# A change to a kernel

A Trainium2 kernel in Tile for eight cores. Each change is traced through the code before it is run; then its result is given, and at the end why.

## The inputs

From the reference program:

~~~python
kernel_name = 'mk_prb_d1_jaxref_r4_c44b06'
~~~

The reference program's inputs, by name, type and shape, before any split over the cores:

~~~text
L0_attn_x: bfloat16 [2, 2048, 256]
L0_attn_W_Q: bfloat16 [16, 64, 256]
L0_attn_b_Q: bfloat16 [16, 64]
L0_attn_W_K: bfloat16 [16, 64, 256]
L0_attn_b_K: bfloat16 [16, 64]
L0_attn_W_V: bfloat16 [16, 64, 256]
L0_attn_b_V: bfloat16 [16, 64]
L0_attn_W_O: bfloat16 [16, 256, 64]
L0_attn_b_O: bfloat16 [256]
L0_ffn_router_weight: bfloat16 [32, 256]
L0_ffn_e_score_correction_bias: bfloat16 [32]
L0_ffn_gate_up_proj: bfloat16 [32, 256, 256]
L0_ffn_down_proj: bfloat16 [32, 256, 128]
L0_ffn_shared_gate: bfloat16 [512, 256]
L0_ffn_shared_up: bfloat16 [512, 256]
L0_ffn_shared_down: bfloat16 [256, 512]
~~~

## The kernel

This version passes the check below.

~~~python
import numpy as np
import ml_dtypes
import concourse.bass as bass
import concourse.tile as tile
from concourse import mybir
from concourse.kernels.custom_comms.mesh import (
    tile_mesh_allgather_device,
    tile_mesh_alltoall_device,
    tile_mesh_reducescatter_device,
)
BF = mybir.dt.bfloat16
F32 = mybir.dt.float32
I32 = mybir.dt.int32
ALU = mybir.AluOpType
ACTF = mybir.ActivationFunctionType
AX = mybir.AxisListType
GROUPS = [list(range(8))]
ROW = 288
ONES2 = float(np.array([0x3F803F80], np.uint32).view(np.float32)[0])
def input_shard_spec():
    heads = ("core_b", "hbm")
    every = ("core_a", "core_b", "hbm")
    return {
        "L0_attn_W_Q": (heads, None, None),
        "L0_attn_W_K": (heads, None, None),
        "L0_attn_W_V": (heads, None, None),
        "L0_attn_b_Q": (heads, None),
        "L0_attn_b_K": (heads, None),
        "L0_ffn_gate_up_proj": (every, None, None),
        "L0_ffn_down_proj": (every, None, None),
    }
def _consts():
    bf = ml_dtypes.bfloat16
    p = np.arange(128)
    ident = np.eye(128)
    same = (p[:, None] // 64) == (p[None, :] // 64)
    tri = (same & (p[:, None] <= p[None, :])).astype(np.float32)
    e = p // 32
    pre = ((e[:, None] == e[None, :]) & (p[:, None] < p[None, :])).astype(np.float32)
    alle = (e[:, None] == e[None, :]).astype(np.float32)
    cbf = np.stack([ident, tri, pre, alle], axis=1).astype(bf)
    j = (p % 32) // 8
    r = p % 8
    base = r * 8 + j * 2
    cf = np.zeros((128, 28), np.float32)
    cf[:, 0] = base
    cf[:, 1] = base + 1
    cf[:, 2] = 4096 + p
    cf[:, 4:20] = (np.arange(16)[None, :] % 4) * 128 + p[:, None]
    for k in range(4):
        cf[:, 20 + k] = e == k
        cf[:, 24 + k] = -1.0 * (e == k)
    return cbf, cf
def kernel(tc: tile.TileContext, ins: dict, outs: list) -> None:
    nc = tc.nc
    out = outs[0]
    x = ins["L0_attn_x"]
    cbf_np, cf_np = _consts()
    cbf_d = nc.inline_tensor(cbf_np, name="cbf_const")
    cf_d = nc.inline_tensor(cf_np, name="cf_const")
    tab_mine = nc.dram_tensor("tab_mine", [512, ROW], BF)
    tab_all = nc.dram_tensor("tab_all", [4096, ROW], BF)
    part_d = nc.dram_tensor("part_d", [4096 + 128, 256], BF)
    rout_d = nc.dram_tensor("rout_d", [512, 256], BF)
    from contextlib import ExitStack
    ctx = ExitStack()
    sb = ctx.enter_context(tc.sbuf_pool(name="sb", bufs=1))
    wk = ctx.enter_context(tc.sbuf_pool(name="wk", bufs=2))
    pp = ctx.enter_context(tc.psum_pool(name="pp", bufs=1))
    ET = mybir.EngineType
    def ps_s():
        return pp.tile([128, 2, 512], F32, name="ps_s", tag="s", bufs=2)
    def ps_st(dt=F32, n=512):
        return pp.tile([128, n], dt, name="ps_st", tag="st", bufs=2)
    def ps_mi(dt=F32, n=512):
        return pp.tile([128, n], dt, name="ps_mi", tag="mi", bufs=1)
    with ctx, nc.allow_non_contiguous_dma(reason="small loads"), tc.manual_schedule(
        engines={ET.PE, ET.Activation, ET.DVE, ET.Pool, ET.SP}
    ):
        def load_T(eng, name, src, rows, cols):
            t = sb.tile([128, cols // 128, rows], BF, name=name)
            eng.dma_start_transpose(out=t[:], in_=src)
            return t
        pid = nc.sync.partition_id()
        xf = x.rearrange("b t d -> (b t) d")
        xt = []
        for c in range(4):
            t = sb.tile([128, 4, 256], BF, name=f"xt{c}")
            nc.sync.dma_start(
                out=t[:],
                in_=xf[bass.ds(pid // 4 * 2048 + c * 512, 512), :].rearrange("(t p) d -> p t d", p=128),
            )
            xt.append(t)
        wkT = load_T(nc.scalar, "wkT", ins["L0_attn_W_K"].rearrange("h k d -> (h k) d"), 256, 256)
        wqT = load_T(nc.scalar, "wqT", ins["L0_attn_W_Q"].rearrange("h k d -> (h k) d"), 256, 256)
        wvT = load_T(nc.scalar, "wvT", ins["L0_attn_W_V"].rearrange("h k d -> (h k) d"), 256, 256)
        cb = sb.tile([128, 4, 128], BF, name="cb")
        nc.gpsimd.dma_start(out=cb[:], in_=cbf_d[:, :, :])
        ident, tri, pre_m, alle = cb[:, 0, :], cb[:, 1, :], cb[:, 2, :], cb[:, 3, :]
        bqk = sb.tile([128, 4], BF, name="bqk")
        nc.gpsimd.dma_start(out=bqk[:, 2:4], in_=ins["L0_attn_b_K"].rearrange("(a h) k -> (h k) a", a=2))
        nc.gpsimd.dma_start(out=bqk[:, 0:2], in_=ins["L0_attn_b_Q"].rearrange("(a h) k -> (h k) a", a=2))
        pidg = nc.gpsimd.partition_id()
        xo = sb.tile([128, 4, 256], BF, name="xo")
        for b in range(2):
            nc.sync.dma_start(
                out=xo[b * 64:(b + 1) * 64, :, :],
                in_=x[b, :, :].rearrange("(j r p) d -> r p j d", r=8, p=64)[bass.ds(pid, 1), :, :, :].rearrange("r p j d -> (r p) j d"),
            )
        cf = sb.tile([128, 28], F32, name="cf")
        nc.sync.dma_start(out=cf[:], in_=cf_d[:, :])
        eb = sb.tile([128, 32], BF, name="eb")
        nc.sync.dma_start(out=eb[:], in_=ins["L0_ffn_e_score_correction_bias"][:].unsqueeze(0).broadcast_to([128, 32]))
        rwT = load_T(nc.sync, "rwT", ins["L0_ffn_router_weight"][:, :], 32, 256)
        wo_n = sb.tile([128, 2, 16, 64], BF, name="wo_n")
        for dt_ in range(2):
            nc.sync.dma_start(
                out=wo_n[:, dt_, :, :],
                in_=ins["L0_attn_W_O"][:, dt_ * 128:(dt_ + 1) * 128, :].rearrange("h d k -> d h k"),
            )
        sgT = load_T(nc.sync, "sgT", ins["L0_ffn_shared_gate"][:, :], 512, 256)
        suT = load_T(nc.sync, "suT", ins["L0_ffn_shared_up"][:, :], 512, 256)
        sdT = load_T(nc.sync, "sdT", ins["L0_ffn_shared_down"][:, :], 256, 512)
        guT = load_T(nc.sync, "guT", ins["L0_ffn_gate_up_proj"].rearrange("e o h -> (e o) h"), 1024, 256)
        dnT = load_T(nc.sync, "dnT", ins["L0_ffn_down_proj"].rearrange("e h i -> (e h) i"), 1024, 128)
        woT = sb.tile([128, 8, 256], BF, name="woT")
        for dt_ in range(2):
            nc.sync.dma_start_transpose(
                out=woT[:, :, dt_ * 128:(dt_ + 1) * 128],
                in_=wo_n[:, dt_, :, :].rearrange("p h k -> p (h k)"),
            )
        bv = sb.tile([128, 8], BF, name="bv")
        nc.sync.dma_start(out=bv[:], in_=ins["L0_attn_b_V"].rearrange("(a h) k -> (h k) a", a=8))
        bo = sb.tile([128, 256], BF, name="bo")
        nc.sync.dma_start(out=bo[:], in_=ins["L0_attn_b_O"][:].unsqueeze(0).broadcast_to([128, 256]))
        wz = sb.tile([128, 512], BF, name="wz")
        nc.gpsimd.memset(wz[:], 0.0)
        def warm_pe(n, w=512):
            for _ in range(n):
                ps = ps_s()
                for k in range(2):
                    nc.tensor.matmul(out=ps[:, k, 0:w], lhsT=wz[:, 0:128], rhs=wz[:, 0:w], start=True, stop=True)
        warm_pe(10)
        QA = [sb.tile([128, 2048], BF, name=f"QA{h}") for h in range(4)]
        KA = [sb.tile([128, 2048], BF, name=f"KA{h}") for h in range(4)]
        V = sb.tile([128, 16, 4, 65], BF, name="V")
        for h in range(4):
            lo = (1 - h % 2) * 64
            nc.vector.memset(QA[h][lo:lo + 64, :].bitcast(F32), 0.0)
            nc.gpsimd.memset(KA[h][lo:lo + 64, :].bitcast(F32), ONES2)
        mcols = [sb.tile([128, 128], BF, name=f"mcol{k}") for k in range(6)]
        for t in mcols:
            nc.gpsimd.memset(t[:], 0.0)
        nc.gpsimd.memset(V[:, :, :, 64:65], 1.0)
        zt = sb.tile([128, 256], BF, name="zt")
        nc.gpsimd.memset(zt[:], 0.0)
        nc.sync.dma_start(
            out=part_d[:, :].rearrange("(n p) c -> p n c", p=128),
            in_=zt[:].unsqueeze(1).broadcast_to([128, 33, 256]),
        )
        iota5 = sb.tile([128, 512], F32, name="iota5")
        nc.gpsimd.iota(iota5[:], [[1, 512]], base=0, channel_multiplier=0, allow_small_or_imprecise_dtypes=True)
        warm = sb.tile([128, 1], F32, name="warm")
        nc.vector.memset(warm[:], 1.0)
        eps = sb.tile([128, 1], F32, name="eps")
        nc.vector.memset(eps[:], 1e-5)
        nc.scalar.activation(out=warm[:], in_=warm[:], func=ACTF.Sqrt)
        bqf = sb.tile([128, 4], F32, name="bqf")
        bq8 = sb.tile([128, 2], F32, name="bq8")
        nc.gpsimd.tensor_copy(out=bqf[:], in_=bqk[:])
        nc.gpsimd.tensor_scalar(out=bq8[:], in0=bqf[:, 0:2], scalar1=0.125, scalar2=None, op0=ALU.mult)
        def ln_stats(src, nm):
            st = wk.tile([128, 4, 6], F32, name=f"st_{nm}", tag="lnst")
            mv = sb.tile([128, 4, 2], F32, name=f"mv_{nm}")
            for i in range(4):
                nc.vector.bn_stats(out=st[:, i, :], in_=src[:, i, :])
            for i in range(4):
                nc.vector.bn_aggr(out=mv[:, i, :], in_=st[:, i, :])
            rs = sb.tile([128, 4], F32, name=f"rs_{nm}")
            nc.scalar.activation(out=rs[:], in_=mv[:, :, 1], func=ACTF.Sqrt, bias=eps[:, 0:1])
            return mv, rs
        xnT = [sb.tile([128, 2, 512], BF, name=f"xnT{c}") for c in range(4)]
        def ln_chunk(c, mv, rs):
            nc.vector.reciprocal(out=rs[:], in_=rs[:])
            xn = wk.tile([128, 4, 256], BF, name="xn")
            for i in (3, 0, 1, 2):
                (nc.gpsimd if i == 3 else nc.vector).tensor_scalar(
                    out=xn[:, i, :], in0=xt[c][:, i, :], scalar1=mv[:, i, 0:1], scalar2=rs[:, i:i + 1],
                    op0=ALU.subtract, op1=ALU.mult,
                )
            pt = ps_st(BF, 1024)
            for dt_ in range(2):
                for i in range(4):
                    nc.tensor.transpose(
                        out=pt[:, dt_ * 512 + i * 128: dt_ * 512 + (i + 1) * 128],
                        in_=xn[:, i, dt_ * 128:(dt_ + 1) * 128], identity=ident,
                    )
            return pt
        def kq_mm(ps, wT, c, pr):
            for dt_ in range(2):
                nc.tensor.matmul(
                    out=ps, lhsT=wT[:, dt_, pr * 128:(pr + 1) * 128], rhs=xnT[c][:, dt_, :],
                    start=dt_ == 0, stop=dt_ == 1,
                )
        def k_evac(ps, c, pr):
            for par in range(2):
                rows = slice(par * 64, par * 64 + 64)
                nc.scalar.activation(
                    out=KA[2 * pr + par][rows, c * 512:(c + 1) * 512], in_=ps[rows], func=ACTF.Identity,
                    bias=bqf[rows, 2 + pr:3 + pr], scale=1.0,
                )
        def q_evac(ps, c, pr):
            for par in range(2):
                rows = slice(par * 64, par * 64 + 64)
                nc.scalar.activation(
                    out=QA[2 * pr + par][rows, c * 512:(c + 1) * 512], in_=ps[rows], func=ACTF.Identity,
                    bias=bq8[rows, pr:pr + 1], scale=0.125,
                )
        def k_pair(c, pr):
            ps = ps_mi()
            kq_mm(ps[:], wkT, c, pr)
            k_evac(ps[:], c, pr)
        def q_pair(c, pr):
            ps = ps_mi()
            kq_mm(ps[:], wqT, c, pr)
            q_evac(ps[:], c, pr)
        def v_half(c, hf, ps):
            for k in range(2):
                i = hf * 2 + k
                for dt_ in range(2):
                    nc.tensor.matmul(
                        out=ps[:, k * 256:(k + 1) * 256], lhsT=xnT[c][:, dt_, i * 128:(i + 1) * 128],
                        rhs=wvT[:, dt_, :], start=dt_ == 0, stop=dt_ == 1,
                    )
            nc.scalar.activation(
                out=V[:, c * 4 + hf * 2:c * 4 + hf * 2 + 2, :, 0:64],
                in_=ps.rearrange("p (t h k) -> p t h k", t=2, h=4), func=ACTF.Copy,
            )
        stages = [(c, pr) for c in range(4) for pr in range(2)]
        items = [(s, qt) for s in range(8) for qt in range(4)]
        NI = len(items)
        mxs = {}
        def unit(t, kc):
            s, qt = items[t]
            c, pr = stages[s]
            q0 = c * 512 + qt * 128
            if kc == 0:
                mxs[t] = wk.tile([128, 2, 4], F32, name="mx", bufs=6)
            ps = ps_s()
            for k in range(2):
                h = 2 * pr + (1 - k)
                rows = slice((1 - k) * 64, (1 - k) * 64 + 64)
                nc.tensor.matmul(
                    out=ps[:, k, :], lhsT=QA[h][rows, q0:q0 + 128], rhs=KA[h][rows, kc * 512:(kc + 1) * 512],
                    start=True, stop=True,
                )
            nc.vector.tensor_reduce(out=mxs[t][:, :, kc], in_=ps[:], axis=AX.X, op=ALU.max)
        def fin_max(t):
            s, qt = items[t]
            c, pr = stages[s]
            q0 = c * 512 + qt * 128
            mc = mcols[t % 6]
            nc.vector.tensor_reduce(
                out=mc[:].rearrange("p (a b) -> p a b", a=2)[:, :, 0], in_=mxs[t][:], axis=AX.X, op=ALU.max, negate=True)
        def fin_pe(t):
            s, qt = items[t]
            c, pr = stages[s]
            q0 = c * 512 + qt * 128
            pt = ps_mi(BF, 128)
            nc.tensor.transpose(out=pt[:], in_=mcols[t % 6][:], identity=ident)
            nc.scalar.activation(out=QA[2 * pr][64:65, q0:q0 + 128], in_=pt[64:65, :], func=ACTF.Copy)
            nc.scalar.activation(out=QA[2 * pr + 1][0:1, q0:q0 + 128], in_=pt[0:1, :], func=ACTF.Copy)
        sts = {}
        avs = {}
        pts = {}
        Ons = {}
        def st_step(g):
            t, k = divmod(g, 8)
            s, qt = items[t]
            c, pr = stages[s]
            h = 2 * pr + k // 4
            q0 = c * 512 + qt * 128
            ps = ps_st()
            for m in range(4):
                kt = (k % 4) * 4 + m
                nc.tensor.matmul(
                    out=ps[:, m * 128:(m + 1) * 128], lhsT=KA[h][:, kt * 128:(kt + 1) * 128],
                    rhs=QA[h][:, q0:q0 + 128], start=True, stop=True,
                )
            pt = wk.tile([128, 512], BF, name="pt", bufs=12)
            nc.scalar.activation(out=pt[:], in_=ps[:], func=ACTF.Exp)
            pts[g] = pt
        def av_step(g):
            t, k = divmod(g, 8)
            s, qt = items[t]
            c, pr = stages[s]
            par = k // 4
            h = 2 * pr + par
            if k == 0:
                avs[t] = pp.tile([128, 2, 65], F32, name="av", tag="av", bufs=1)
            av = avs[t]
            pt = pts.pop(g)
            for m in range(4):
                kt = (k % 4) * 4 + m
                nc.tensor.matmul(
                    out=av[:, par, :], lhsT=pt[:, m * 128:(m + 1) * 128], rhs=V[:, kt, h, :],
                    start=k == 0 and m == 0, stop=k == 7 and m == 3, skip_group_check=True,
                )
        a2a_src = [sb.tile([128, 8, 64], BF, name=f"a2s{s}") for s in range(8)]
        a2a_dst = [sb.tile([128, 8, 64], BF, name=f"a2d{s}") for s in range(8)]
        def av_fin(t):
            s, qt = items[t]
            avc = wk.tile([128, 2, 65], F32, name="avc")
            nc.scalar.activation(out=avc[:], in_=avs.pop(t)[:], func=ACTF.Copy)
            rl = wk.tile([128, 2], F32, name="rl")
            nc.vector.reciprocal(out=rl[:], in_=avc[:, :, 64])
            if qt == 0:
                Ons[s] = wk.tile([128, 4, 2, 64], BF, name="On")
            nc.gpsimd.tensor_tensor(
                out=Ons[s][:, qt, :, :], in0=avc[:, :, 0:64],
                in1=rl[:].unsqueeze(2).broadcast_to([128, 2, 64]), op=ALU.mult,
            )
        def a2a(s):
            pt = ps_mi(BF, 512)
            On = Ons.pop(s)
            for qt in range(4):
                nc.tensor.transpose(
                    out=pt[:, qt * 128:(qt + 1) * 128], in_=On[:, qt, :, :].rearrange("p a b -> p (a b)"), identity=ident)
            nc.scalar.activation(out=a2a_src[s][:].rearrange("p r t -> p (r t)"), in_=pt[:], func=ACTF.Copy)
            tile_mesh_alltoall_device(tc, a2a_dst[s][:], a2a_src[s][:], replica_groups=GROUPS)
        xnf = sb.tile([128, 4, 256], F32, name="xnf")
        tab = sb.tile([128, 4, ROW], BF, name="tab")
        xlo = sb.tile([128, 4, 256], BF, name="xlo")
        xoT = sb.tile([128, 2, 512], BF, name="xoT")
        xlT = sb.tile([128, 2, 512], BF, name="xlT")
        mr = sb.tile([128, 8, 16], BF, name="mr")
        pre = sb.tile([128, 4, 256], F32, name="pre")
        def own_ln():
            mv, rs = stat
            nc.vector.reciprocal(out=rs[:], in_=rs[:])
            for i in range(4):
                nc.vector.tensor_scalar(
                    out=xnf[:, i, :], in0=xo[:, i, :], scalar1=mv[:, i, 0:1], scalar2=rs[:, i:i + 1],
                    op0=ALU.subtract, op1=ALU.mult,
                )
            nc.gpsimd.tensor_copy(out=tab[:, :, 0:256], in_=xnf[:])
            nc.gpsimd.tensor_tensor(out=xlo[:], in0=xnf[:], in1=tab[:, :, 0:256], op=ALU.subtract)
        def own_T(src, dst):
            pt = ps_mi(BF, 1024)
            for dt_ in range(2):
                for i in range(4):
                    nc.tensor.transpose(
                        out=pt[:, dt_ * 512 + i * 128: dt_ * 512 + (i + 1) * 128],
                        in_=src[:, i, dt_ * 128:(dt_ + 1) * 128], identity=ident,
                    )
            nc.vector.tensor_copy(out=dst[:].rearrange("p a t -> p (a t)"), in_=pt[:])
        def router():
            plg = ps_mi(F32, 128)
            for i in range(4):
                n = 0
                for src in (xoT, xlT):
                    for dt_ in range(2):
                        nc.tensor.matmul(
                            out=plg[:, i * 32:(i + 1) * 32], lhsT=src[:, dt_, i * 128:(i + 1) * 128],
                            rhs=rwT[:, dt_, :], start=n == 0, stop=n == 3,
                        )
                        n += 1
            sc = sb.tile([128, 4, 32], F32, name="sc")
            nc.scalar.activation(out=sc[:].rearrange("p a b -> p (a b)"), in_=plg[:], func=ACTF.Exp, scale=-1.0)
            nc.vector.tensor_scalar(out=sc[:], in0=sc[:], scalar1=1.0, scalar2=None, op0=ALU.add)
            nc.vector.reciprocal(out=sc[:], in_=sc[:])
            scb = sb.tile([128, 4, 32], F32, name="scb")
            nc.vector.tensor_tensor(out=scb[:], in0=sc[:], in1=eb[:].unsqueeze(1).broadcast_to([128, 4, 32]), op=ALU.add)
            mx8 = sb.tile([128, 4, 8], F32, name="mx8")
            for i in range(4):
                nc.vector.max(out=mx8[:, i, :], in_=scb[:, i, :])
            msk = sb.tile([128, 4, 32], F32, name="msk")
            nc.vector.tensor_tensor(out=msk[:], in0=scb[:], in1=mx8[:, :, 7:8].broadcast_to([128, 4, 32]), op=ALU.is_ge)
            mk = sb.tile([128, 8, 4, 4], BF, name="mk")
            nc.vector.tensor_copy(out=mk[:], in_=msk[:].rearrange("p j (s e) -> p s j e", s=8))
            wt = sb.tile([128, 4, 32], F32, name="wt")
            nc.vector.tensor_tensor(out=wt[:], in0=sc[:], in1=msk[:], op=ALU.mult)
            wsum = sb.tile([128, 4], F32, name="wsum")
            nc.vector.tensor_reduce(out=wsum[:], in_=wt[:], axis=AX.X, op=ALU.add)
            nc.vector.tensor_scalar(out=wsum[:], in0=wsum[:], scalar1=1e-20, scalar2=None, op0=ALU.add)
            nc.vector.reciprocal(out=wsum[:], in_=wsum[:])
            nc.vector.tensor_scalar(out=wsum[:], in0=wsum[:], scalar1=2.5, scalar2=None, op0=ALU.mult)
            nc.vector.tensor_tensor(out=tab[:, :, 256:288], in0=wt[:], in1=wsum[:].unsqueeze(2).broadcast_to([128, 4, 32]), op=ALU.mult)
            tile_mesh_alltoall_device(tc, mr[:], mk[:].rearrange("p s j e -> p s (j e)"), replica_groups=GROUPS)
            nc.sync.dma_start(out=tab_mine[:, :].rearrange("(j p) f -> p j f", p=128), in_=tab[:])
            tile_mesh_allgather_device(tc, tab_all[:, :], tab_mine[:, :], replica_groups=GROUPS)
        hs = sb.tile([128, 4, 512], BF, name="hs")
        xb = sb.tile([128, 4, 256], F32, name="xb")
        sh = {}
        def sh_bias():
            bias_o = sb.tile([128, 256], F32, name="bias_o")
            bvb = sb.tile([128, 8, 128], BF, name="bvb")
            nc.gpsimd.tensor_copy(out=bvb[:], in_=bv[:].unsqueeze(2).broadcast_to([128, 8, 128]))
            ps = ps_mi(F32, 256)
            for k in range(8):
                nc.tensor.matmul(out=ps[:], lhsT=bvb[:, k, :], rhs=woT[:, k, :], start=k == 0, stop=k == 7)
            nc.vector.tensor_tensor(out=bias_o[:], in0=ps[:], in1=bo[:], op=ALU.add)
            nc.gpsimd.tensor_tensor(out=xb[:], in0=xo[:], in1=bias_o[:].unsqueeze(1).broadcast_to([128, 4, 256]), op=ALU.add)
        def sh_gate(si):
            pg = ps_mi()
            for dt_ in range(2):
                nc.tensor.matmul(out=pg[:], lhsT=sgT[:, dt_, si * 128:(si + 1) * 128], rhs=xoT[:, dt_, :], start=dt_ == 0, stop=dt_ == 1)
            th = wk.tile([128, 512], BF, name="th2")
            nc.scalar.activation(out=th[:], in_=pg[:], func=ACTF.Tanh, scale=0.5)
            a = wk.tile([128, 512], BF, name="sa", tag="eg2")
            nc.vector.scalar_tensor_tensor(out=a[:], in0=th[:], scalar=1.0, in1=pg[:], op0=ALU.add, op1=ALU.mult)
            sh[si] = a
        def sh_up(si):
            pu = ps_mi()
            for dt_ in range(2):
                nc.tensor.matmul(out=pu[:], lhsT=suT[:, dt_, si * 128:(si + 1) * 128], rhs=xoT[:, dt_, :], start=dt_ == 0, stop=dt_ == 1)
            nc.vector.tensor_tensor(out=hs[:, si, :], in0=sh.pop(si)[:], in1=pu[:], op=ALU.mult)
        def sh_down(i2):
            py = ps_mi()
            for k in range(2):
                i = i2 * 2 + k
                for si in range(4):
                    nc.tensor.matmul(out=py[:, k * 256:(k + 1) * 256], lhsT=hs[:, si, i * 128:(i + 1) * 128], rhs=sdT[:, si, :], start=si == 0, stop=si == 3)
            nc.vector.scalar_tensor_tensor(
                out=pre[:, i2 * 2:i2 * 2 + 2, :].rearrange("p a b -> p (a b)"), in0=py[:], scalar=0.5,
                in1=xb[:, i2 * 2:i2 * 2 + 2, :].rearrange("p a b -> p (a b)"), op0=ALU.mult, op1=ALU.add)
        idx_g = sb.tile([128, 16], I32, name="idx_g")
        idx_s = sb.tile([128, 16], I32, name="idx_s")
        ext = sb.tile([128, 2, 68], BF, name="ext")
        cnt = sb.tile([128, 2], BF, name="cnt")
        lsb = sb.tile([128, 128], BF, name="lsb")
        ge = sb.tile([128, 2, 2, 512], BF, name="ge")
        exm = sb.tile([128, 2, 4, 2, 68], BF, name="exm")
        r16 = sb.tile([128, 16, 68], F32, name="r16")
        def pos1():
            mperm = sb.tile([128, 4, 4, 8], BF, name="mperm")
            nc.vector.tensor_copy(out=mperm[:], in_=mr[:].rearrange("p r (j e) -> p e j r", e=4))
            pl = ps_mi(F32, 128)
            nc.tensor.matmul(out=pl[:], lhsT=tri, rhs=mperm[:].rearrange("p e j r -> p (e j r)"), start=True, stop=True)
            nc.vector.tensor_copy(out=lsb[:], in_=pl[:])
        def pos2():
            plt = ps_mi(BF, 128)
            nc.tensor.transpose(out=plt[:], in_=lsb[:], identity=ident)
            nc.vector.tensor_copy(out=ext[:, :, 0:64], in_=plt[:].rearrange("p (b t) -> p b t", b=2))
            nc.vector.tensor_copy(out=cnt[:], in_=ext[:, :, 63])
        def pos3():
            pT = ps_mi(F32, 4)
            nc.tensor.matmul(out=pT[:, 0:2], lhsT=pre_m, rhs=cnt[:], start=True, stop=True)
            nc.tensor.matmul(out=pT[:, 2:3], lhsT=alle, rhs=cnt[:, 0:1], start=True, stop=True)
            ts = sb.tile([128, 4], F32, name="ts")
            nc.vector.tensor_copy(out=ts[:, 0:3], in_=pT[:, 0:3])
            nc.vector.tensor_tensor(out=ts[:, 1:2], in0=ts[:, 1:2], in1=ts[:, 2:3], op=ALU.add)
            te = sb.tile([128, 2], F32, name="te")
            nc.vector.tensor_tensor(out=te[:], in0=ts[:, 0:2], in1=cnt[:], op=ALU.add)
            tse = sb.tile([128, 2, 2], F32, name="tse")
            nc.vector.tensor_scalar(out=tse[:, 0, :], in0=ts[:, 0:2], scalar1=512.0, scalar2=None, op0=ALU.min)
            nc.vector.tensor_scalar(out=tse[:, 1, :], in0=te[:], scalar1=512.0, scalar2=None, op0=ALU.min)
            nc.vector.tensor_copy(out=ext[:, :, 64], in_=tse[:, 0, :])
            nc.vector.tensor_tensor(out=ext[:, :, 65], in0=tse[:, 0, :], in1=ext[:, :, 64], op=ALU.subtract)
            nc.vector.tensor_copy(out=ext[:, :, 66], in_=cf[:, 0:2])
            nc.vector.memset(ext[:, :, 67:68], 1.0)
            for a in range(2):
                for b in range(2):
                    nc.vector.tensor_scalar(out=ge[:, a, b, :], in0=iota5[:], scalar1=tse[:, a, b:b + 1], scalar2=None, op0=ALU.is_ge)
        def pos4():
            for a in range(2):
                nc.vector.tensor_tensor(
                    out=exm[:, a, :, :, :].rearrange("p e b f -> p e (b f)"),
                    in0=ext[:].rearrange("p b f -> p (b f)").unsqueeze(1).broadcast_to([128, 4, 136]),
                    in1=cf[:, 20 + 4 * a:24 + 4 * a].unsqueeze(2).broadcast_to([128, 4, 136]), op=ALU.mult)
        def pos5(e):
            pr = ps_mi(F32, 272)
            for k in range(4):
                n = 0
                for a in range(2):
                    for b in range(2):
                        nc.tensor.matmul(
                            out=pr[:, k * 68:(k + 1) * 68], lhsT=ge[:, a, b, k * 128:(k + 1) * 128], rhs=exm[:, a, e, b, :],
                            start=n == 0, stop=n == 3,
                        )
                        n += 1
            nc.vector.tensor_copy(out=r16[:, e * 4:(e + 1) * 4, :].rearrange("p a b -> p (a b)"), in_=pr[:])
        def pos6():
            cl = sb.tile([128, 16], F32, name="cl")
            nc.vector.tensor_tensor(out=cl[:], in0=cf[:, 4:20], in1=r16[:, :, 64], op=ALU.subtract)
            nc.vector.tensor_tensor(out=cl[:], in0=cl[:], in1=r16[:, :, 65], op=ALU.subtract)
            cmp = sb.tile([128, 16, 64], BF, name="cmp")
            nc.vector.tensor_tensor(out=cmp[:], in0=r16[:, :, 0:64], in1=cl[:].unsqueeze(2).broadcast_to([128, 16, 64]), op=ALU.is_le)
            tok = sb.tile([128, 16], F32, name="tok")
            nc.vector.tensor_reduce(out=tok[:], in_=cmp[:], axis=AX.X, op=ALU.add)
            nc.vector.scalar_tensor_tensor(out=tok[:], in0=r16[:, :, 66], scalar=64.0, in1=tok[:], op0=ALU.mult, op1=ALU.add)
            nc.vector.tensor_tensor(out=tok[:], in0=tok[:], in1=r16[:, :, 67], op=ALU.mult)
            nc.vector.tensor_copy(out=idx_g[:], in_=tok[:])
            inv = sb.tile([128, 16], F32, name="inv")
            nc.vector.tensor_scalar(out=inv[:], in0=r16[:, :, 67], scalar1=-1.0, scalar2=1.0, op0=ALU.mult, op1=ALU.add)
            nc.vector.scalar_tensor_tensor(out=tok[:], in0=inv[:], scalar=cf[:, 2:3], in1=tok[:], op0=ALU.mult, op1=ALU.add)
            nc.vector.tensor_copy(out=idx_s[:], in_=tok[:])
        xes, wss, egs, eus = {}, {}, {}, {}
        def ex_gather(e):
            xe = wk.tile([128, 4, ROW], BF, name="xe")
            for k in range(4):
                ct = e * 4 + k
                nc.gpsimd.indirect_dma_start(
                    out=xe[:, k, :], out_offset=None, in_=tab_all[:, :],
                    in_offset=bass.IndirectOffsetOnAxis(ap=idx_g[:, ct:ct + 1].bitcast(mybir.dt.uint32), axis=0),
                )
            xes[e] = xe
        def ex_T(e):
            xe = xes[e]
            ws = wk.tile([128, 4], F32, name="ws")
            nc.gpsimd.tensor_scalar(
                out=ws[:].unsqueeze(2), in0=xe[:, :, bass.ds(256 + pidg * 4 + e, 1)], scalar1=0.5, scalar2=None, op0=ALU.mult,
            )
            wss[e] = ws
            xeT = wk.tile([128, 2, 512], BF, name="xeT")
            pt = ps_mi(BF, 1024)
            for dt_ in range(2):
                for k in range(4):
                    nc.tensor.transpose(
                        out=pt[:, dt_ * 512 + k * 128: dt_ * 512 + (k + 1) * 128],
                        in_=xe[:, k, dt_ * 128:(dt_ + 1) * 128], identity=ident,
                    )
            nc.vector.tensor_copy(out=xeT[:].rearrange("p a t -> p (a t)"), in_=pt[:])
            xes[e] = xeT
        def ex_gate(e):
            xeT = xes[e]
            pg = ps_mi()
            for dt_ in range(2):
                nc.tensor.matmul(out=pg[:], lhsT=guT[:, dt_, e * 256:e * 256 + 128], rhs=xeT[:, dt_, :], start=dt_ == 0, stop=dt_ == 1)
            g = wk.tile([128, 512], BF, name="eg2")
            nc.vector.tensor_scalar(out=g[:], in0=pg[:], scalar1=7.0, scalar2=None, op0=ALU.min)
            th = wk.tile([128, 512], BF, name="th2")
            nc.scalar.activation(out=th[:], in_=g[:], func=ACTF.Tanh, scale=0.5)
            egs[e] = (g, th)
        def ex_up(e):
            xeT = xes.pop(e)
            pu = ps_mi()
            for dt_ in range(2):
                nc.tensor.matmul(out=pu[:], lhsT=guT[:, dt_, e * 256 + 128:e * 256 + 256], rhs=xeT[:, dt_, :], start=dt_ == 0, stop=dt_ == 1)
            u = wk.tile([128, 512], BF, name="eu")
            nc.vector.tensor_scalar(out=u[:], in0=pu[:], scalar1=7.0, scalar2=-7.0, op0=ALU.min, op1=ALU.max)
            g, th = egs.pop(e)
            nc.vector.tensor_tensor(out=u[:], in0=u[:], in1=g[:], op=ALU.mult)
            hh = wk.tile([128, 512], BF, name="hh")
            nc.vector.scalar_tensor_tensor(out=hh[:], in0=th[:], scalar=1.0, in1=u[:], op0=ALU.add, op1=ALU.mult)
            eus[e] = hh
        def ex_down(e, k2):
            hh = eus[e]
            py = ps_mi()
            for k in range(2):
                kk = k2 * 2 + k
                nc.tensor.matmul(out=py[:, k * 256:(k + 1) * 256], lhsT=hh[:, kk * 128:(kk + 1) * 128], rhs=dnT[:, 0, e * 256:(e + 1) * 256], start=True, stop=True)
            for k in range(2):
                kk = k2 * 2 + k
                yw = wk.tile([128, 256], BF, name="yw", bufs=6)
                nc.scalar.activation(out=yw[:], in_=py[:, k * 256:(k + 1) * 256], func=ACTF.Copy, scale=wss[e][:, kk:kk + 1])
                ct = e * 4 + kk
                nc.gpsimd.indirect_dma_start(
                    out=part_d[:, :], out_offset=bass.IndirectOffsetOnAxis(ap=idx_s[:, ct:ct + 1].bitcast(mybir.dt.uint32), axis=0),
                    in_=yw[:], in_offset=None, compute_op=ALU.add,
                )
        rt = sb.tile([128, 4, 256], BF, name="rt")
        def routed_rs():
            tile_mesh_reducescatter_device(
                tc, rout_d[:, :], part_d[0:4096, :], "R (S n) c -> S n c", replica_groups=GROUPS,
            )
            nc.sync.dma_start(out=rt[:], in_=rout_d[:, :].rearrange("(j p) c -> p j c", p=128))
        def routed_add():
            nc.gpsimd.tensor_tensor(out=pre[:], in0=pre[:], in1=rt[:], op=ALU.add)
        def out_part(s):
            c, pr = stages[s]
            ps = ps_mi(F32, 256)
            for n in range(4):
                for b in range(2):
                    nc.tensor.matmul(
                        out=ps[b * 64:(b + 1) * 64, :], lhsT=a2a_dst[s][:, b * 4 + n, :],
                        rhs=woT[:, n * 2 + pr, :], start=n == 0, stop=n == 3,
                    )
            if pr == 0:
                nc.vector.tensor_tensor(out=pre[:, c, :], in0=ps[:], in1=pre[:, c, :], op=ALU.add)
                return
            fin = wk.tile([128, 256], BF, name="fin")
            nc.vector.tensor_tensor(out=fin[:], in0=ps[:], in1=pre[:, c, :], op=ALU.add)
            ev = wk.tile([128, 8, 256], BF, name="ev")
            tile_mesh_allgather_device(tc, ev[:], fin[:], "R p f -> S p R f", replica_groups=GROUPS)
            for b in range(2):
                (nc.sync if b else nc.scalar if c == 3 else nc.sync).dma_start(
                    out=out[b, c * 512:(c + 1) * 512, :].rearrange("(r p) d -> p r d", p=64),
                    in_=ev[b * 64:(b + 1) * 64, :, :],
                )
        bg = []
        bg += [(0, own_ln), (1, lambda: own_T(tab, xoT)), (1, lambda: own_T(xlo, xlT)), (1, router)]
        bg += [(2, lambda: q_pair(1, 0)), (2, lambda: q_pair(1, 1)), (2, sh_bias)]
        for si in range(4):
            bg += [(3, lambda si=si: sh_gate(si)), (3, lambda si=si: sh_up(si))]
        bg += [(3, lambda: sh_down(0)), (3, lambda: sh_down(1))]
        bg += [(4, lambda c=c, pr=pr: q_pair(c, pr)) for c in (2, 3) for pr in range(2)]
        bg += [(8, pos1), (8, pos2), (8, pos3), (8, pos4)]
        bg += [(9, lambda e=e: pos5(e)) for e in range(4)]
        bg += [(9, pos6), (9, lambda: ex_gather(0)), (9, lambda: ex_gather(1))]
        for e in range(4):
            t0 = 12 + 2 * e
            bg += [(t0, lambda e=e: ex_T(e)), (t0, lambda e=e: ex_gate(e)), (t0, lambda e=e: ex_up(e))]
            if e + 2 < 4:
                bg += [(t0, lambda e=e: ex_gather(e + 2))]
            bg += [(t0, lambda e=e: ex_down(e, 0)), (t0, lambda e=e: ex_down(e, 1))]
        bg += [(23, routed_rs)]
        bg += [(26, lambda: out_part(0)), (26, lambda: out_part(2)), (26, lambda: out_part(4)), (28, routed_add),
               (28, lambda: out_part(1)), (29, lambda: out_part(3)), (29, lambda: out_part(5)), (31, lambda: out_part(6))]
        bgq = list(bg)
        def xT_copy(c, pt):
            nc.vector.tensor_copy(out=xnT[c][:].rearrange("p a t -> p (a t)"), in_=pt[:])
        alt = [0]
        def ps_alt():
            alt[0] ^= 1
            return ps_mi() if alt[0] else pp.tile([128, 512], F32, name="ps_av", tag="av", bufs=1)
        def kq(which, c, pr):
            ps = ps_alt()
            kq_mm(ps[:], wkT if which == "k" else wqT, c, pr)
            (k_evac if which == "k" else q_evac)(ps[:], c, pr)
        st0 = ln_stats(xt[0], "c0")
        st1 = ln_stats(xt[1], "c1")
        T0 = ln_chunk(0, *st0)
        warm_pe(2)
        st2 = ln_stats(xt[2], "c2")
        xT_copy(0, T0)
        kq("k", 0, 0)
        kq("q", 0, 0)
        T1 = ln_chunk(1, *st1)
        warm_pe(2)
        st3 = ln_stats(xt[3], "c3")
        xT_copy(1, T1)
        kq("k", 1, 0)
        warm_pe(2)
        T2 = ln_chunk(2, *st2)
        xT_copy(2, T2)
        kq("k", 2, 0)
        warm_pe(2)
        T3 = ln_chunk(3, *st3)
        stat = ln_stats(xo, "o")
        xT_copy(3, T3)
        kq("k", 3, 0)
        units = [(t, kc) for t in range(NI) for kc in range(4)]
        units[0:8] = [(0, 0), (0, 1), (0, 2), (1, 0), (1, 1), (0, 3), (1, 2), (1, 3)]
        un = 0
        def emit_units(n):
            nonlocal un
            while un < min(n, len(units)):
                unit(*units[un])
                t_ = units[un][0]
                un += 1
                if sum(1 for u in units[:un] if u[0] == t_) == 4:
                    fin_max(t_)
        nc.scalar.activation(out=warm[:], in_=warm[:], func=ACTF.Exp)
        emit_units(8)
        alt[0] = 0
        fin_pe(0)
        G = NI * 8
        st_step(0)
        early = [lambda c=c, hf=hf: v_half(c, hf, ps_mi()[:]) for c in range(4) for hf in range(2)]
        early += [lambda: q_pair(0, 1)] + [lambda c=c: k_pair(c, 1) for c in range(4)]
        ga = 0
        for g in range(G + 1):
            lag = 1 if g >= 16 else (10 if g < 9 else 17 - g)
            while ga < g and (g - ga >= lag):
                av_step(ga)
                ga += 1
                if ga % 8 == 0:
                    av_fin(ga // 8 - 1)
            if g + 1 < G:
                st_step(g + 1)
            if g == G:
                break
            t, k = divmod(g, 8)
            if t == 0:
                emit_units(8 + k)
            elif k % 2 == 1:
                emit_units(4 * (t + 3) + (k - 1) // 2)
            if early and k != 4:
                early.pop(0)()
            if k == 4 and t + 1 < NI:
                fin_pe(t + 1)
            if k == 2 and t % 4 == 0 and t > 0:
                a2a(t // 4 - 1)
            elif k in (0, 2, 6) and not early and bgq and bgq[0][0] <= t:
                bgq.pop(0)[1]()
        assert un == len(units), un
        while bgq:
            bgq.pop(0)[1]()
        a2a(7)
        out_part(7)
~~~

## The check

Each version is built for the chip and then run in the instruction-level simulator with its race detector on. The run must end, and the outputs must be finite and agree with the reference within bounds. A version can fail by a data race, a semaphore race, a deadlock, NaN or inf, wrong values, a read of memory that it has not written, or a refusal by the build. The simulator fills memory that was never written with NaN and refuses most reads of bytes that still belong to an earlier tile. Tile gives a tile its slot at its first write; tiles of one tag take their slots in the order in which the code first writes them, while other ready work may be reordered; a deadlock over slots is found when the kernel is built. The race detector takes semaphore waits and drains, with what follows from them, as order. Queue order serves between TensorE's matmuls and transposes, except in the row-tile case below; on another engine it does not order a compute instruction's write after an earlier compute instruction's read, whatever the distance. It also counts as data races, when nothing orders them, two engines on one PSUM bank and 32-partition quadrant, reads included; two matmuls from different row tiles of one tiling mode into one bank and quadrant; and two Pool instructions in which different Q7 cores both read or both write the same 16 partitions, the cores being counted from each operand's start partition. A wait on an engine's compute instruction covers its earlier compute instructions. Most reads of SBUF or PSUM bytes last written under another tensor's name are refused, padding included.

## Change 1, to the kernel above

~~~diff
--- before.py
+++ after.py
@@ -673,9 +673,10 @@
                 break
             t, k = divmod(g, 8)
             if t == 0:
-                emit_units(8 + k)
-            elif k % 2 == 1:
-                emit_units(4 * (t + 3) + (k - 1) // 2)
+                if k % 2 == 1:
+                    emit_units(8 + k + 1)
+            elif k % 4 == 3:
+                emit_units(4 * (t + 3) + (k + 1) // 2)
             if early and k != 4:
                 early.pop(0)()
             if k == 4 and t + 1 < NI:
~~~

### Trace

1. The diff has one hunk, in the main `g` loop.
   - At `t == 0`, `emit_units(8 + k)` on every k becomes `emit_units(8 + k + 1)` on odd k only.
   - At `t >= 1`, `emit_units(4 * (t + 3) + (k - 1) // 2)` on odd k becomes `emit_units(4 * (t + 3) + (k + 1) // 2)` on k = 3 and 7.
   - It touches when `unit` and `fin_max` are issued: tag "s" (2 slots of PSUM), tag "mx" (6), `mcols` (6), and the reads of `QA` and `KA`. No shape, pool or semaphore changes.

2. The old counts. At t=0, `un` goes 8, 9, ..., 15. At t=1 it is 16 at k=1, 17 at k=3, 18 at k=5 and 19 at k=7. At t=2 it is 20 at k=1.
   The new counts. At t=0 they are 10, 12, 14, 16 at k = 1, 3, 5, 7. At t=1 they are 18 at k=3 and 20 at k=7. At t=2 they are 22 and 24. Middle trip t=15: 74 at k=3, 76 at k=7. At t=28, k=7 the count is 4*31+4 = 128, so `assert un == len(units)` holds at the end.

3. Does `fin_pe(t + 1)` at k=4 still follow its `fin_max`? At t=0 item 1 is done inside `emit_units(8)`. At t=1 item 2 needs units 8 to 11, which are issued by t=0, k=3. At t=2 item 3 needs units up to 15, issued by t=0, k=7. Later the lead is about three items. The order holds.

4. Can `fin_max` overwrite an `mcols` slot before it is transposed? At t, k=7 the newest finished item is t+3, using slot (t+3)%6, last used by item t-3. `fin_pe(t-3)` was issued at trip t-4, k=4. The slot is free, and "mx" has six slots for at most a few open items. Both close on these counts.

5. Tag "s": two units in a row take four PE matmuls and two VectorE reduces across two slots. Each `ps_s()` in `unit` is followed by its own `tensor_reduce`, which frees the slot without needing any later instruction. No cycle arises.

6. Do the units at t=0 find their operands? Units 8 to 15 are items 2 and 3, stage (0, 0). They read `QA[0]`, `QA[1]` columns 256 to 511, and `KA[0]`, `KA[1]`. Those were written by `kq("q", 0, 0)` and `kq("k", c, 0)` for c = 0..3 before the loop. All present.

7. Item 4 is the first of stage (0, 1), so h is 2 and 3. Its units are 16 to 19, and they need `q_pair(0, 1)` and `k_pair(c, 1)`, which stand in `early`. That list is eight `v_half`, then `q_pair(0, 1)`, then four `k_pair`, popped once per trip except at k=4.
   At t=0, seven pops take `v_half` 0 to 6. At t=1: k=0 takes the last `v_half`, k=1 `q_pair(0, 1)`, k=2 `k_pair(0, 1)`, k=3 `k_pair(1, 1)`, k=5 `k_pair(2, 1)`, k=6 `k_pair(3, 1)`.

8. In a trip, `emit_units` stands before `early.pop(0)()`. At t=1, k=3 the new code issues units 16 and 17, namely (4, 0) and (4, 1). Unit (4, 0) reads columns 0:512, written at k=2. Unit (4, 1) reads `KA[h][rows, kc * 512:(kc + 1) * 512]`, columns 512:1024, whose writer `k_pair(1, 1)` is popped only afterwards in that same trip.
   The old code issued (4, 1) at k=5, after that pop.

9. Does anything else write those bytes? With k=0 in `unit`, h=3 and rows are 64:128. The memset of `KA[3]` uses `lo = (1 - 3 % 2) * 64 = 0`, so only rows 0:64. With k=1, h=2 and rows are 0:64, while its memset covers rows 64:128. `KA` comes from `sb` with one buffer and a name of its own, and no other line writes these halves. Could Tile wait for the later write? Its dependencies follow the order of the code, so the later `k_evac` becomes a write after this read. The matmul therefore reads memory never written, which the simulator holds as NaN.

10. Remaining places. Units (4, 2) and (4, 3) go at t=1, k=7, after the pops at k=5 and k=6. Stage 2 starts at t=5, k=3 with unit 32, while `q_pair(1, 0)` is popped at t=3. Stage 4 starts at t=13, with `q_pair(2, 0)` popped at t=7. These hold.

11. Weighing: one fault, certain on every schedule, is the read of `KA[3]` and `KA[2]` columns 512:1024 before any write. The forecast is a failure as a read of unwritten memory; the same fault could instead be reported as the NaN that it feeds into `mxs[4]`.

Verdict before the run: it reads memory that it has not written, or goes out of bounds (chance of passing: 4 in 100).

### Result

The version read memory that it had not written, or went out of bounds.

~~~text
concourse.bass_interp.WorkerFailure: Worker process crashed during simulation: 1 (exit code 1), 2 (exit code 1), 3 (exit code 1), 4 (exit code 1), 5 (exit code 1), 6 (exit code 1), 7 (exit code 1), 8 (exit code 1)
Worker 1 raised RuntimeError: Attempt to read data for sbuf tensor KA3_196 (id: 36) accessed memory that's uninitialized
(The other workers' errors are in this exception's `raised`, and on stderr.)
~~~

## Trying a fix

Step 8 already found this fault. The message names `KA3_196`, which is `KA[3]`: at t=1, k=3 unit (4, 1) reads its columns 512:1024 before `k_pair(1, 1)` is popped. Popping `early` ahead of the emission supplies the order and keeps every count of the change.

~~~diff
--- before.py
+++ after.py
@@ -673,4 +673,6 @@
                 break
             t, k = divmod(g, 8)
+            if early and k != 4:
+                early.pop(0)()
             if t == 0:
                 if k % 2 == 1:
@@ -678,6 +680,4 @@
             elif k % 4 == 3:
                 emit_units(4 * (t + 3) + (k + 1) // 2)
-            if early and k != 4:
-                early.pop(0)()
             if k == 4 and t + 1 < NI:
                 fin_pe(t + 1)
~~~

At t=1, k=3 `k_pair(1, 1)` now precedes units 16 and 17; units 18 and 19 follow the pops at k=5 and k=6. Later stages find their `q_pair` trips earlier, unit 32 at t=5 and unit 48 at t=9 included. The swapped pieces use tags "mi" and "s", each evacuated by its own instruction, so no slot cycle is expected. No space is added. The small remaining risk is a second fault hidden behind the early read. Chance of passing: 94 in 100.

The patched version passed the check.

The run confirms that the read of unwritten memory is gone and that no second fault hid behind it; the patched version was not run on a chip. The patch cures the fault and keeps every count of the change. It gives up the old order on odd k: while `early` lasts, its entry now stands ahead of the units in the engines' queues. Only t=1, k=3 needed that.

## Why change 1 failed

The message, "accessed memory that's uninitialized", reports a read whose writer comes later in the code. A read needs its writer earlier in the code, because Tile takes dependencies in that order and makes a later writer wait for the read instead.

The kernel before the change reached a count of 17 at k=3 and 18 only at k=5, after the pop of `k_pair(1, 1)`.

A chip could be harmed too (not run): the matmul would use leftover bytes, and the resulting maximum feeds `QA`. A bad shift cancels in the normalisation unless `Exp` overflows, vanishes or meets NaN.

The trace in hindsight. The forecast was right, for the right cause. Step 8 decided it, on the pop schedule of step 7; step 9 closed the escape through the memset. The recount agrees: 8 + 1 + 4 = 13 entries in `early`, seven popped at t=0 and six at t=1 (k = 0, 1, 2, 3, 5, 6). The deciding steps 7, 8 and 9 hold. The result settles the doubt in step 11: the uninitialized read is reported, not NaN in `mxs[4]`. No step rested on left-out lines.

To carry over. When a change batches issues in a software-pipelined loop, list for each trip what the earlier call now reads and which pop of the background list writes it, including the order of the two calls inside one trip.
